# A change to a kernel

A Trainium2 kernel in raw Bass. Each change is traced through the code before it is run; then its result is given, and at the end why.

## The inputs

From the reference program:

~~~python
kernel_name = 'mk_gnn_ffn_d1_gnn_r8_9b589e'
~~~

The reference program's inputs, by name, type and shape:

~~~text
x: float32 [6250, 256]
src: int32 [200000]
dst: int32 [200000]
edge_attr_4: float32 [200000, 4]
edge_attr_8: float32 [200000, 8]
node_vec1: float32 [6250, 1]
L0_gnn_W_sc0: float32 [64, 64]
L0_gnn_W_sc1: float32 [64, 64]
L0_gnn_W_lin1_0: float32 [64, 64]
L0_gnn_W_lin1_1: float32 [64, 64]
L0_gnn_fc_w0: float32 [8, 64]
L0_gnn_fc_w1: float32 [64, 256]
L0_gnn_W_lin2_0: float32 [128, 64]
L0_gnn_W_lin2_1: float32 [128, 64]
L0_ffn_router_w: float32 [8, 256]
L0_ffn_w1: float32 [8, 256, 256]
L0_ffn_b1: float32 [8, 256]
L0_ffn_w2: float32 [8, 256, 256]
L0_ffn_b2: float32 [8, 256]
~~~

## The kernel

This version passes the check below. Parts that the changes do not touch are left out, as marked.

~~~python
from contextlib import ExitStack
import numpy as np
import concourse.bass as bass
from concourse import mybir
F32 = mybir.dt.float32
I32 = mybir.dt.int32
U32 = mybir.dt.uint32
ALU = mybir.AluOpType
ACT = mybir.ActivationFunctionType
AX = mybir.AxisListType
P = 128
N, E = 6250, 200000
MUL, NB, RN = 64, 8, 64
D = 4 * MUL
Y = 2 * D
NT = -(-N // P)
SUBS, QS = 4, 4
WIN = QS * P
GROUP = SUBS * WIN
GT = SUBS * QS
NG = -(-E // GROUP)
BLK = 4
NBLK = -(-NG // BLK)
NGP = NBLK * BLK
EPAD = NGP * GROUP
RANKS = P // SUBS
NE, TOPK = 8, 2
CT = 2
CW = CT * P
NC = -(-NT // CT)
NTP = NC * CT
NPAD = NTP * P
# ... lines 33 to 35 left out
C_S = float(np.float32(np.sin(np.pi / 8.0)))
C_X = float(np.float32(np.cos(np.pi / 8.0)))
INV_M = 1.0 / np.sqrt(MUL)
# ... lines 39 to 43 left out
S_AT, _at = {}, 0
for _d, (_a, _b) in REACH.items():
    S_AT[_d] = _at
    _at += _b - _a
S_COLS = _at
DRIFT = 32
JLOW = -DRIFT
JCOLS = 64 + 2 * DRIFT
def since(eng, sem, value):
    if not isinstance(value, int) or value > 0:
        eng.wait_ge(sem, value)
# ... lines 55 to 57 left out
def by_groups(eng, step):
# ... lines 59 to 61 left out
    with eng.Fori(2, NG // 8) as i:
        for s in range(8):
            step(i, s)
    for s in range(NG % 8):
        step(NG // 8, s)
class Chain:
    def __init__(self, eng, sem):
        self.eng, self.sem, self.count = eng, sem, 0
    def then(self, ins):
# ... lines 71 to 80 stand in the diff
            return ctx.enter_context(nc.sbuf_tensor(name, shape, dt))
        def semw(name):
            return whole.enter_context(nc.semaphore(name))
        zcol = sb("zcol", [P, NTP])
        ident = sb("ident", [P, P])
        ones = sb("ones", [P, P])
        eps_col = sb("eps_col", [P, 1])
        wl2 = sb("wl2", [P, 2, MUL])
        wsc_s = sb("wsc_s", [P, 2, P])
# ... lines 90 to 92 left out
        b1_s = sb("b1_s", [P, NE, 2])
        b2_s = sb("b2_s", [NE, D])
        fc0_s = sb("fc0_s", [48, P])
        fc1_s = sb("fc1_s", [P, D])
        riota = sb("riota", [P, RANKS])
        jota = sb("jota", [P, JCOLS])
        eighth = sb("eighth", [P, NE])
        rank = sb("rank", [P, NG * GT])
        ncol = sb("ncol", [P, NG])
# ... lines 102 to 116 stand in the diff
        with ExitStack() as c1:
            def s1(name, shape, dt=F32):
# ... lines 119 to 138 stand in the diff
            ncol_i = s1("ncol_i", [P, NG], I32)
# ... lines 140 to 194 stand in the diff
                    chain.then(pool.iota(nodes[:, :], [[1, 1]], base=0, channel_multiplier=STEP_NODES, allow_small_or_imprecise_dtypes=True))
# ... lines 196 to 213 stand in the diff
                    for h in range(2):
# ... lines 215 to 314 stand in the diff
            def s2(name, shape, dt=F32):
                return sb(name, shape, dt, c2)
            def sem(name):
                return c2.enter_context(nc.semaphore(name))
            hid = [s2(f"hid{v}", [P, 2, WIN]) for v in range(2)]
            xs = [s2(f"xs{v}", [P, QS, SUBS, D]) for v in range(2)]
            mid = [s2(f"mid{q}", [P, SUBS, Y]) for q in range(QS)]
            eq = s2("eq", [P, GT, RANKS])
            sel = [s2(f"sel{v}", [P, GT, 4, RANKS]) for v in range(2)]
            part = [s2(f"part{k}", [P, Y]) for k in range(8)]
            S = s2("S", [P, S_COLS])
            yT = s2("yT", [P, 4, CW])
            xnT = s2("xnT", [P, CT, D])
            X = [s2(f"X{k}", [P, CT, D]) for k in range(2)]
# ... lines 329 to 348 left out
            pair = c2.enter_context(nc.psum_tensor("pair", [P, 2, 512], F32))
            misc = pair[:, 0, :]
            h_ps = pair[:, 1, :].rearrange("p (m n) -> p m n", m=2)
            e_ps = c2.enter_context(nc.psum_tensor("e_ps", [P, CT, D], F32))
            pool_went_on, dve_went_on, g_went_on = sem("pool_went_on"), sem("dve_went_on"), sem("g_went_on")
            xs_in = [[sem(f"xs_in{v}{q}") for q in range(QS)] for v in range(2)]
            hid_mm, silu_done, w_mm, eq_done, sel_done, mid_done, y_mm, part_done = (
                sem("hid_mm"), sem("silu_done"), sem("w_mm"), sem("eq_done"), sem("sel_done"), sem("mid_done"), sem("y_mm"), sem("part_done"))
            S_done, yT_mm, yT_taken, o_mm, o_taken = sem("S_done"), sem("yT_mm"), sem("yT_taken"), sem("o_mm"), sem("o_taken")
            X_in = [sem(f"X_in{k}") for k in range(2)]
            X_last_in, xnT_in = sem("X_last_in"), sem("xnT_in")
            bn2, var2, std_done, norm_step, tn_done, X_done = sem("bn2"), sem("var2"), sem("std_done"), sem("norm_step"), sem("tn_done"), sem("X_done")
            tnT_mm, tnT_taken, logit_mm, shift_step, shifted, powered, top_step, comb_done = (
                sem("tnT_mm"), sem("tnT_taken"), sem("logit_mm"), sem("shift_step"), sem("shifted"), sem("powered"), sem("top_step"), sem("comb_done"))
            combT_mm, combT_taken, bias_mm, bias_added = sem("combT_mm"), sem("combT_taken"), sem("bias_mm"), sem("bias_added")
            up_mm, gelu_done, down_mm, acc_done = sem("up_mm"), sem("gelu_done"), sem("down_mm"), sem("acc_done")
            out_done = [sem(f"out_done{k}") for k in range(2)]
            out_last = sem("out_last")
            g_const, g_zero, g_cleared, g_in, g_src, g_gather, g_old, g_put = (
                sem("g_const"), sem("g_zero"), sem("g_cleared"), sem("g_in"), sem("g_src"), sem("g_gather"), sem("g_old"), sem("g_put"))
            g_hid, g_silu, g_w, g_sel, g_row, g_sum, g_new, g_dve, g_y_in, g_out = (
# ... lines 370 to 380 left out
            def yT_mms(pe, c, k, half, sources):
                n, begun = 0, False
                for ub in (2 * half, 2 * half + 1):
                    to = misc[:, (ub % 2) * CW:(ub % 2 + 1) * CW]
                    for slot, a, b, at in sources:
                        last = pe.matmul(to[:, a:b], part[slot][:, ub * P:(ub + 1) * P], at, start=not begun, stop=True, skip_group_check=True)
                        begun = True
                last.then_inc(yT_mm, 1)
# ... lines 389 to 425 left out
                        last = pe.matmul(e_ps[:, t, :], g_s[e % 2][:, m, t * P:(t + 1) * P], w2_s[:, e, m, :], start=(m == 0), stop=(m == 1))
                last.then_inc(down_mm, 1)
            def gelus(act, c, e, tiles):
                for m in range(2):
# ... lines 430 to 438 stand in the diff
                last.then_inc(bn2, 1)
                dve.wait_ge(bn2, c + 1)
                dve.sem_inc(dve_went_on, 1)
                for t in range(tiles):
                    last = dve.bn_aggr(mv2[:, t, :], st2[:, t, :])
                last.then_inc(var2, 1)
            def norms(dve, c, xb, tiles):
                dve.reciprocal(rstd2[:, 0:tiles], std2[:, 0:tiles]).then_inc(norm_step, 1)
# ... lines 447 to 451 left out
                dve.tensor_tensor(xb[:, 0:tiles, :], xb[:, 0:tiles, :], tn[:, 0:tiles, :], ALU.add).then_inc(X_done, 1)
            def shifts(dve, c, tiles):
                logit = misc[:, 0:tiles * NE].rearrange("p (t e) -> p t e", e=NE)
                dve.tensor_reduce(top[0][:, 0:tiles], logit, AX.X, ALU.max).then_inc(shift_step, 1)
                dve.wait_ge(shift_step, c + 1)
                dve.tensor_tensor(rest[:, 0:tiles, :], logit, top[0][:, 0:tiles, None].to_broadcast((P, tiles, NE)), ALU.subtract).then_inc(shifted, 1)
            def choose(dve, c, k, tiles):
# ... lines 459 to 487 left out
                dve.tensor_tensor(comb[k][:, 0:tiles, :], pick[0][:, 0:tiles, :], wide(top[2]), ALU.mult).then_inc(comb_done, 1)
            def bias_add(dve, c, xb, tiles):
                dve.tensor_tensor(xb[:, 0:tiles, :], misc[:, 0:tiles * D].rearrange("p (t d) -> p t d", t=tiles), xb[:, 0:tiles, :], ALU.add).then_inc(bias_added, 1)
# ... lines 491 to 502 left out
            def segment(pe, c, acc, lhs, m, first):
                to = acc.rearrange("p (b u) -> p b u", u=MUL)
# ... lines 505 to 513 left out
            def exists(c):
                return not isinstance(c, int) or c >= 0
            with nc.Block() as block:
                @block.sync
                def _(sp):
                    bad = sp.value_load(flag[0:1, 0:1], min_val=0, max_val=1)
                    with sp.If(bad == 0):
                        xt = x.rearrange("(t p) d -> p t d", p=P)
                        ot = out.rearrange("(t p) d -> p t d", p=P)
                        def load_chunk(c, k, j):
                            if isinstance(c, int) and c == LASTC:
                                sp.dma_start(X_last[:, :, :], xt[:, CT * c:NT, :]).then_inc(X_last_in, 16)
                            else:
# ... lines 527 to 533 stand in the diff
                                sp.dma_start(ot[:, CT * c:NT, :], X_last[:, :, :]).then_inc(out_last, 16)
                            else:
                                sp.dma_start(ot[:, bass.ds(CT * c, CT), :], X[k][:, :, :]).then_inc(out_done[k], 16)
                        def step(i, s):
                            g, b, r, half = 8 * i + s, 2 * i + s // 4, s % 4, s // 4
                            if r == 0:
                                if exists(b - 1):
                                    load_chunk(b - 1, 1 - half, i if half else i - 1)
                                if not isinstance(b, int) or 1 <= b < NBLK - 1:
# ... lines 543 to 548 stand in the diff
                            if r == 3 and exists(b - 2):
                                store_chunk(b - 2, half)
                        by_groups(sp, step)
                        load_chunk(LASTC, LASTC % 2, 0)
# ... lines 553 to 557 left out
                    with sp.Else():
                        sp.wait_ge(g_zero, 1)
                        with sp.Fori(0, NTP) as t:
                            sp.dma_start(y_sums[bass.ds(t * P, P), :], part[0][:, :]).then_inc(g_cleared, 16)
                        sp.wait_ge(g_cleared, 16 * NTP)
                        with sp.Fori(0, NBLK) as b:
                            for col in range(BLK * GT):
                                r, q, pos = col // GT, col % GT // SUBS, col % SUBS
                                par, h, n = pos // 2, pos % 2, b * (BLK * GT) + col
                                sp.dma_start(e8_s[0][0:NB, 0:P], e8[bass.ds(b * BLK + r, 1), h, par * NB:(par + 1) * NB, q * P:(q + 1) * P].rearrange("g f e -> (g f) e")).then_inc(g_in, 16)
                                with nc.allow_non_contiguous_dma(reason="one value a partition"):
                                    sp.dma_start(src_s[0][:, 0:1], src[bass.ds(b, 1), :, col:col + 1].rearrange("b p t -> (b p) t")).then_inc(g_src, 16)
                                    sp.dma_start(dcol_i[:, :], dst[:, bass.ds(n, 1)]).then_inc(g_src, 16)
                                sp.dma_start(sh_s[0][:, 0, :], sh[bass.ds(b, 1), :, col * 4:col * 4 + 4].rearrange("b p t -> (b p) t")).then_inc(g_src, 16)
                                sp.wait_ge(g_put, 16 * (n + 1))
                                sp.sem_inc(g_went_on, 1)
                        with sp.Fori(0, NC) as c:
# ... lines 575 to 581 stand in the diff
                            sp.sem_inc(g_went_on, 1)
                @block.gpsimd
                def _(pool):
                    pool.affine_select(out=before[:, :], in_=ones[:, :], compare_op=ALU.is_gt, fill=0.0,
                                       base=0, pattern=[[-1, P]], channel_multiplier=1).then_inc(g_const, 1)
                    def hold(sem, value):
                        pool.wait_ge(sem, value)
                        pool.sem_inc(pool_went_on, 1)
                    bad = pool.value_load(flag[0:1, 0:1], min_val=0, max_val=1)
# ... lines 591 to 605 left out
                    with pool.Else():
                        with pool.Fori(0, NGP * GT) as s:
                            hold(g_src, 48 * (s + 1))
                            pool.indirect_dma_start(xs[0][:, 0, 0, :], None, h_table,
                                                    bass.IndirectOffsetOnAxis(ap=src_s[0][:, 0:1], axis=0)).then_inc(g_gather, 16)
                            hold(g_row, 2 * (s + 1))
                            hold(g_gather, 16 * (s + 1))
                            pool.indirect_dma_start(part[1][:, :], None, y_sums,
                                                    bass.IndirectOffsetOnAxis(ap=row_s[0][:, 0:1], axis=0)).then_inc(g_old, 16)
                            hold(g_new, s + 1)
                            pool.indirect_dma_start(y_sums, bass.IndirectOffsetOnAxis(ap=row_s[1][:, 0:1], axis=0), part[0][:, :], None,
                                                    bounds_check=NPAD - 1, oob_is_err=False).then_inc(g_put, 16)
                        pool.wait_ge(g_put, 16 * NGP * GT)
                @block.scalar
                def _(act):
                    bad = act.value_load(flag[0:1, 0:1], min_val=0, max_val=1)
                    with act.If(bad == 0):
                        def silu(g, v):
                            act.wait_ge(hid_mm, g + 1)
                            since(act, w_mm, 4 * g - 4)
                            act.activation(hid[v][:, :, :], pair[:, :, :], ACT.Silu, scale=HID_SCALE).then_inc(silu_done, 1)
                        def take_part(g, slot, b, r):
                            act.wait_ge(y_mm, 4 * g + 4)
                            since(act, yT_mm, 2 * b if r == 3 else 2 * b - 2)
                            act.copy(part[slot][:, :], y_ps[:, :]).then_inc(part_done, 1)
                        def deviation(c):
                            act.wait_ge(var2, c + 1)
                            act.activation(std2[:, 0:tiles_of(c)], mv2[:, 0:tiles_of(c), 1], ACT.Sqrt, bias=eps_col[:, 0:1]).then_inc(std_done, 1)
# ... lines 634 to 722 left out
                def _(pe):
                    bad = pe.value_load(flag[0:1, 0:1], min_val=0, max_val=1)
                    pe.wait_ge(moe_w_in, 32)
                    with pe.If(bad == 0):
# ... lines 727 to 836 left out
                        pe.wait_ge(o_taken, c)
# ... lines 838 to 847 left out
                        pe.wait_ge(o_taken, c + 1)
# ... lines 849 to 874 left out
                    with pe.Else():
                        with pe.Fori(0, NGP * GT) as s:
                            pe.wait_ge(g_in, 16 * (s + 1))
                            pe.matmul(misc[0:RN, 0:P], fc0_s[0:NB, 0:RN], e8_s[0][0:NB, 0:P], start=True, stop=True).then_inc(g_hid, 1)
# ... lines 879 to 881 left out
                            pe.transpose(h_ps[:, 0, 0:P], S[:, 0:P], ident[:, :]).then_inc(g_sum, 1)
                            pe.wait_ge(g_sel, 3 * s + 3)
                            for c in range(4):
                                last = segment(pe, c, y_ps[:, :], sel[0][:, c, :, :].rearrange("p a r -> p (a r)"), mid[0][:, 0, :], c == 0)
# ... lines 886 to 895 stand in the diff
                            tnT_mms(pe, c, CT)
                            pe.wait_ge(tnT_taken, c + 1)
                            logit_mms(pe, c, 0, CT)
# ... lines 899 to 909 left out
                def _(dve):
                    dve.memset(part[0][:, :], 0.0).then_inc(g_zero, 1)
                    bad = dve.value_load(flag[0:1, 0:1], min_val=0, max_val=1)
                    with dve.If(bad == 0):
                        def compare(g):
                            since(dve, sel_done, 4 * g)
                            dve.tensor_tensor(eq[:, :, :], riota[:, None, :].to_broadcast((P, GT, RANKS)),
                                              rank[:, bass.ds(g * GT, GT)][:, :, None].to_broadcast((P, GT, RANKS)), ALU.is_equal).then_inc(eq_done, 1)
                        def select(g, v, half, r, i, q):
# ... lines 919 to 922 left out
                            since(dve, y_mm, 4 * g + q - 7)
                            at = r * GT + q * SUBS
                            dve.tensor_tensor(sel[v][:, q * SUBS:(q + 1) * SUBS, :, :], eq[:, q * SUBS:(q + 1) * SUBS, None, :].to_broadcast((P, SUBS, 4, RANKS)),
                                              sh_s[half][:, at:at + SUBS, :, None].to_broadcast((P, SUBS, 4, RANKS)), ALU.mult).then_inc(sel_done, 1)
                        def messages(g, v, k, q):
                            dve.wait_ge(w_mm, 4 * g + q + 1)
                            full = not isinstance(g, int) or g < NG - 1
                            dve.wait_ge(xs_in[v][q], 64 * k + 64 if full else 64 * k + 16 * len([p for p in range(SUBS) if g * GROUP + WINDOW_AT[p] * WIN < E]))
                            since(dve, y_mm, 4 * g + q - 3)
# ... lines 932 to 941 stand in the diff
                            if isinstance(c, int) and c == LASTC:
                                dve.wait_ge(X_last_in, 16)
                            else:
                                dve.wait_ge(X_in[k], 16 * j + 16)
                            since(dve, tn_done, c)
                            residuals(dve, c, x_tile(c, k), tiles_of(c))
                        def norm(c, k):
                            dve.wait_ge(std_done, c + 1)
                            since(dve, tnT_mm, c)
# ... lines 951 to 1023 left out
                    with dve.Else():
                        dve.wait_ge(g_const, 1)
                        with dve.Fori(0, NGP * GT) as s:
# ... lines 1027 to 1031 left out
                            dve.tensor_scalar(S[:, 0:P], dcol[:, 0:1].to_broadcast((P, P)), 1.0, None, ALU.mult).then_inc(g_sel, 1)
                            dve.tensor_scalar(row_s[0][:, :], dcol[:, :], 1.0, None, ALU.mult).then_inc(g_row, 1)
# ... lines 1034 to 1039 left out
                            step(3, dve.scalar_tensor_tensor(S[:, 2 * P:3 * P], same, 1.0, before[:, :], ALU.mult, ALU.mult, accum_out=first[:, 0:1]))
                            step(4, dve.tensor_scalar(first[:, 1:2], first[:, 0:1], SKIP, dcol[:, 0:1], ALU.mult, ALU.add))
                            dve.tensor_copy(row_s[1][:, :], first[:, 1:2]).then_inc(g_row, 1)
                            dve.wait_ge(g_w, s + 1)
                            dve.wait_ge(g_gather, 16 * (s + 1))
                            products(dve, w_ps[0][:, 0, 0:1, :], xs[0][:, 0, 0:1, :], mid[0][:, 0:1, :]).then_inc(g_sel, 1)
                            dve.wait_ge(g_sum, 2 * s + 2)
# ... lines 1047 to 1052 stand in the diff
                            dve.wait_ge(std_done, c + 1)
                            norms(dve, c, X[0], CT)
                            dve.wait_ge(logit_mm, c + 1)
                            shifts(dve, c, CT)
# ... lines 1057 to 1067 left out
def kernel(x, src, dst, edge_attr_4, edge_attr_8, node_vec1, L0_gnn_W_sc0, L0_gnn_W_sc1, L0_gnn_W_lin1_0,
# ... lines 1069 to 1072 left out
    def padded(a, rows, value=0):
        a = np.asarray(a)
        out = np.full((rows,) + a.shape[1:], value, a.dtype)
        out[:a.shape[0]] = a
        return out
# ... lines 1078 to 1092 left out
    dst_pad = padded(dst, EPAD, N - 1)
    dst_nat = padded(dst_pad[:NG * GROUP], EPAD + GROUP, NPAD)
    dst_nat[NG * GROUP] = N - 1
    starts = dst_nat[:NG * GROUP + WIN:WIN]
    here = starts[:-1].reshape(NG, SUBS)
    in_place = here[:, WINDOW_AT]
    e8 = padded(edge_attr_8, EPAD).reshape(NGP, 2, 2, P, QS, NB)
    w_sc = [on_diagonal(L0_gnn_W_sc0, L0_gnn_W_sc1), on_diagonal(L0_gnn_W_sc1, L0_gnn_W_sc1)]
# ... lines 1101 to 1107 stand in the diff
        "firsts": np.stack([here, starts[1:].reshape(NG, SUBS)], axis=1),
        "bases": np.concatenate([in_place.reshape(SUBS, NG), in_place.T]),
        "sh": by_block(padded(edge_attr_4, EPAD)),
        "e8": e8.transpose(0, 1, 2, 5, 4, 3).reshape(NGP, 2, 2 * NB, WIN),
        "wlin": np.stack(w_lin, axis=1), "wsc": np.stack(w_sc, axis=1),
        "fc0": on_diagonal(L0_gnn_fc_w0, L0_gnn_fc_w0), "fc1": L0_gnn_fc_w1, "w_l20": L0_gnn_W_lin2_0, "w_l21": L0_gnn_W_lin2_1,
        "router_t": np.asarray(L0_ffn_router_w).T[order].reshape(2, P, NE).transpose(1, 0, 2),
        "w1": np.asarray(L0_ffn_w1)[:, order, :].reshape(NE, 2, P, D).transpose(2, 0, 1, 3),
# ... lines 1116 to 1129 left out
~~~

## The check

Each version is built for the chip and then run in the instruction-level simulator with its race detector on. The run must end, and the outputs must be finite and agree with the reference within bounds. A version can fail by a data race, a semaphore race, a deadlock, NaN or inf, wrong values, a read of memory that it has not written, or a refusal by the build. The simulator fills memory that was never written with NaN and refuses most reads of bytes that still belong to an earlier tile.

## Change 1, to the kernel above

~~~diff
--- before.py
+++ after.py
@@ -71,10 +71,10 @@
         self.count += 1
         ins.then_inc(self.sem, 1)
         self.eng.wait_ge(self.sem, self.count)
-def gnn_moe(nc, x, z, src, dst, dst_nat, firsts, bases, sh, e8, wlin, wsc, fc0, fc1, w_l20, w_l21,
+def gnn_moe(nc, x, z, zt, src, dst, dst_nat, firsts, bases, sh, e8, wlin, wsc, fc0, fc1, w_l20, w_l21,
             router_t, w1, b1, w2, b2, out):
     h_table = nc.dram_tensor("h_table", (NT * P, D), F32, kind="Internal").ap()
-    xnT_d = nc.dram_tensor("xnT_d", (NTP, P, D), F32, kind="Internal").ap()
+    xnT_d = nc.dram_tensor("xnT_d", (NC, P, CT, D), F32, kind="Internal").ap()
     y_sums = nc.dram_tensor("y_sums", (NPAD, Y), F32, kind="Internal").ap()
     with ExitStack() as whole:
         def sb(name, shape, dt=F32, ctx=whole):
@@ -102,15 +102,19 @@
         flag = sb("flag", [1, 1], I32)
         src_s = [sb(f"src_s{k}", [P, BLK * GT], I32) for k in range(2)]
         sh_s = [sb(f"sh_s{k}", [P, BLK * GT, 4]) for k in range(2)]
+        zrow = sb("zrow", [P, CW])
         e8_s = [sb(f"e8_s{v}", [48, WIN]) for v in range(2)]
         src_in = [semw(f"src_in{k}") for k in range(2)]
         sh_in = [semw(f"sh_in{k}") for k in range(2)]
         e8_in = [semw(f"e8_in{v}") for v in range(2)]
         moe_w_in = semw("moe_w_in")
+        zrow_in = semw("zrow_in")
         def load_src(sp, b, half):
             sp.dma_start(src_s[half][:, :], src[bass.ds(b, 1), :, :].rearrange("b p t -> (b p) t")).then_inc(src_in[half], 16)
         def load_sh(sp, b, half):
             sp.dma_start(sh_s[half][:, :, :].rearrange("p t c -> p (t c)"), sh[bass.ds(b, 1), :, :].rearrange("b p t -> (b p) t")).then_inc(sh_in[half], 16)
+        def load_z(sp, c):
+            sp.dma_start(zrow[:, :], z[:, bass.ds(c * CW, CW)].to_broadcast((P, CW))).then_inc(zrow_in, 16)
         def load_e8(sp, g, v):
             for h in range(2):
                 sp.dma_start(e8_s[v][32 * h:32 * h + 2 * NB, :], e8[bass.ds(g, 1), h, :, :].rearrange("g f e -> (g f) e")).then_inc(e8_in[v], 16)
@@ -119,20 +123,22 @@
                 return sb(name, shape, dt, c1)
             def sem(name):
                 return c1.enter_context(nc.semaphore(name))
-            CHUNKS, PER = 7, NT // 7
+            LOADS = [(0, 3), (3, 7), (7, 14), (14, 21), (21, 28), (28, 35), (35, 42), (42, 49)]
+            PAIRS = NC
             X_all = s1("X_all", [P, NT, D])
             st = s1("st", [P, NT, 6])
             mv = s1("mv", [P, NT, 2])
-            rstd = s1("rstd", [P, NT])
+            rz = s1("rz", [P, NT])
             std = s1("std", [P, NT])
             wlin_s = s1("wlin_s", [P, 2, P])
-            xn = [s1(f"xn{u}", [P, D]) for u in range(4)]
-            xnT1 = [s1(f"xnT_all{u}", [P, D]) for u in range(4)]
-            hrow = [s1(f"hrow{u}", [P, D]) for u in range(4)]
-            z_h = s1("z_h", [P, NT])
+            xn = [s1(f"xn{u}", [P, CT, D]) for u in range(3)]
+            xnT_p = [s1(f"xnT_p{u}", [P, CT, D]) for u in range(4)]
+            hrow = [s1(f"hrow{u}", [P, CT, D]) for u in range(4)]
             dst_a = s1("dst_a", [NG, GROUP + 1], I32)
             dst_i = s1("dst_i", [P, NG * GT], I32)
+            dst_f = s1("dst_f", [NG, GROUP + 1])
             diff = s1("diff", [NG, GROUP])
+            base_bf = s1("base_bf", [P, NG, SUBS])
             base_i = s1("base_i", [NG, 2, SUBS], I32)
             base_f = s1("base_f", [NG, 2, SUBS])
             base_b = s1("base_b", [P, NG, SUBS], I32)
@@ -140,55 +146,65 @@
             nodes = s1("nodes", [P, 1])
             off = s1("off", [P, NG])
             bad = s1("bad", [P, 8])
-            tps = [c1.enter_context(nc.psum_tensor(f"tps{u}", [P, 512], F32)) for u in range(2)]
-            lin_ps = [c1.enter_context(nc.psum_tensor(f"lin_ps{u}", [P, 512], F32)) for u in range(2)]
+            tps = [c1.enter_context(nc.psum_tensor(f"tps{u}", [P, CT, D], F32)) for u in range(2)]
+            lin_ps = [c1.enter_context(nc.psum_tensor(f"lin_ps{u}", [P, CT, D], F32)) for u in range(2)]
             flag_ps = c1.enter_context(nc.psum_tensor("flag_ps", [P, 512], F32))
-            x_in = [sem(f"x_in{c}") for c in range(CHUNKS)]
+            x_in = [sem(f"x_in{c}") for c in range(len(LOADS))]
             w_in, wl_in, z_in, dst_in, base_in = sem("w_in"), sem("wl_in"), sem("z_in"), sem("dst_in"), sem("base_in")
-            pool_const, pool_step = sem("pool_const"), sem("pool_step")
+            pool_const, pool_step, check_step = sem("pool_const"), sem("pool_step"), sem("check_step")
             dve_step, bn_done, var_ready, std_ready = sem("dve_step"), sem("bn_done"), sem("var_ready"), sem("std_ready")
-            const_ready, z_ready = sem("const_ready"), sem("z_ready")
+            const_ready, w_scaled = sem("const_ready"), sem("w_scaled")
             xn_ready, tr_ready, xnT_ready, lin_ready, h_ready = (
                 sem("xn_ready"), sem("tr_ready"), sem("xnT_ready"), sem("lin_ready"), sem("h_ready"))
             h_out = [sem(f"h_out{u}") for u in range(4)]
             xnT_out = [sem(f"xnT_out{u}") for u in range(4)]
             bad_ready, bad_ps = sem("bad_ready"), sem("bad_ps")
+            def pair_tiles(p):
+                return min(CT, NT - CT * p)
+            def load_of(t):
+                return next(c for c, (a, b) in enumerate(LOADS) if a <= t < b)
             with nc.Block() as block:
                 @block.sync
                 def _(sp):
                     sp.dma_start(dst_a[:, :], bass.AP(dst_nat.tensor, 0, [[GROUP, NG], [1, GROUP + 1]])).then_inc(dst_in, 16)
                     sp.dma_start(base_i[:, :, :], firsts).then_inc(dst_in, 16)
-                    xt = x.rearrange("(t p) d -> p t d", p=P)
-                    for c in range(CHUNKS):
-                        sp.dma_start(X_all[:, c * PER:(c + 1) * PER, :], xt[:, c * PER:(c + 1) * PER, :]).then_inc(x_in[c], 16)
                     sp.dma_start(dst_i[:, :], dst[:, 0:NG * GT]).then_inc(base_in, 16)
                     sp.dma_start(base_b[:, :, :].rearrange("p g j -> p (g j)"),
                                  bases.rearrange("j g -> (j g)")[None, 0:NG * SUBS].to_broadcast((P, NG * SUBS))).then_inc(base_in, 16)
                     for j in range(SUBS):
                         sp.dma_start(ncol_i[j * RANKS:(j + 1) * RANKS, :],
                                      bases[SUBS + j:SUBS + j + 1, :].to_broadcast((RANKS, NG))).then_inc(base_in, 16)
-                    for k in range(2):
-                        load_src(sp, k, k)
-                        load_sh(sp, k, k)
-                        load_e8(sp, k, k)
-                    for t in range(NT):
-                        u = t % 4
-                        sp.wait_ge(xnT_ready, t + 1)
-                        sp.dma_start(xnT_d[t, :, :], xnT1[u][:, :]).then_inc(xnT_out[u], 16)
-                        if t == NT - 1:
-                            sp.dma_start(xnT_d[NT, :, :], xnT1[u][:, :]).then_inc(xnT_out[u], 16)
-                        sp.wait_ge(h_ready, t + 1)
-                        sp.dma_start(h_table[t * P:(t + 1) * P, :], hrow[u][:, :]).then_inc(h_out[u], 16)
+                    for p in range(PAIRS):
+                        u, n = p % 4, pair_tiles(p)
+                        sp.wait_ge(xnT_ready, p + 1)
+                        sp.dma_start(xnT_d[p, :, 0:n, :], xnT_p[u][:, 0:n, :]).then_inc(xnT_out[u], 16)
+                        if n < CT:
+                            sp.dma_start(xnT_d[p, :, n:CT, :], xnT_p[u][:, 0:CT - n, :]).then_inc(xnT_out[u], 16)
+                        sp.wait_ge(h_ready, p + 1)
+                        sp.dma_start(h_table.rearrange("(t p) d -> p t d", p=P)[:, CT * p:CT * p + n, :], hrow[u][:, 0:n, :]).then_inc(h_out[u], 16)
+                        if p == PAIRS // 2:
+                            for k in range(2):
+                                load_src(sp, k, k)
+                                load_sh(sp, k, k)
+                                load_e8(sp, k, k)
+                            load_z(sp, 0)
                     for u in range(4):
-                        sp.wait_ge(h_out[u], 16 * len(range(u, NT, 4)))
-                        sp.wait_ge(xnT_out[u], 16 * (len(range(u, NT, 4)) + (u == (NT - 1) % 4)))
+                        sp.wait_ge(h_out[u], 16 * len(range(u, PAIRS, 4)))
+                        sp.wait_ge(xnT_out[u], 16 * (len(range(u, PAIRS, 4)) + (u == (PAIRS - 1) % 4)))
                 @block.gpsimd
                 def _(pool):
+                    xt = x.rearrange("(t p) d -> p t d", p=P)
+                    for c, (a, b) in enumerate(LOADS[:3]):
+                        pool.dma_start(X_all[:, a:b, :], xt[:, a:b, :]).then_inc(x_in[c], 16)
                     chain = Chain(pool, pool_step)
                     chain.then(pool.memset(ident[:, :], 0.0))
                     pool.memset(ones[:, :], 1.0)
                     chain.then(pool.affine_select(out=ident[:, :], in_=ident[:, :], compare_op=ALU.not_equal, fill=1.0,
                                                   base=0, pattern=[[-1, P]], channel_multiplier=1))
+                    pool.sem_inc(pool_const, 1)
+                    for c, (a, b) in enumerate(LOADS):
+                        if c >= 3:
+                            pool.dma_start(X_all[:, a:b, :], xt[:, a:b, :]).then_inc(x_in[c], 16)
                     chain.then(pool.iota(riota[:, :], [[1, RANKS]], base=0, channel_multiplier=0, allow_small_or_imprecise_dtypes=True))
                     chain.then(pool.iota(jota[:, :], [[1, JCOLS]], base=JLOW, channel_multiplier=0, allow_small_or_imprecise_dtypes=True))
                     chain.then(pool.iota(eighth[:, :], [[-1, NE]], base=NE, channel_multiplier=0, allow_small_or_imprecise_dtypes=True))
@@ -196,18 +212,72 @@
                     for j in range(SUBS):
                         chain.then(pool.iota(off[j * RANKS:(j + 1) * RANKS, :], [[-STEP_NODES, NG]], base=0, channel_multiplier=1,
                                              allow_small_or_imprecise_dtypes=True))
-                    pool.sem_inc(pool_const, 1)
-                    pool.wait_ge(x_in[CHUNKS - 1], 16)
+                    chain.then(pool.memset(bad[:, :], 0.0))
+                    pool.wait_ge(dst_in, 16 * 2)
+                    pool.tensor_copy(base_f[:, :, :], base_i[:, :, :])
+                    chain.then(pool.tensor_copy(dst_f[:, :], dst_a[:, :]))
+                    chain.then(pool.tensor_tensor(diff[:, :], dst_f[:, 1:GROUP + 1], dst_f[:, 0:GROUP], ALU.subtract))
+                    chain.then(pool.tensor_scalar(diff[:, :], diff[:, :], 0.0, None, ALU.is_lt))
+                    n = GROUP // 2
+                    while n > 1:
+                        chain.then(pool.tensor_tensor(diff[:, 0:n], diff[:, 0:n], diff[:, n:2 * n], ALU.add))
+                        n //= 2
+                    chain.then(pool.tensor_tensor(bad[0:NG, 0:1], diff[:, 0:1], diff[:, 1:2], ALU.add))
+                    chain.then(pool.tensor_tensor(bad[0:NG, 2:3], base_f[:, 0, 0:1], nodes[0:NG, :], ALU.subtract))
+                    chain.then(pool.tensor_tensor(diff[:, 0:SUBS], base_f[:, 1, :], base_f[:, 0, :], ALU.subtract))
+                    chain.then(pool.tensor_scalar(diff[:, 0:SUBS], diff[:, 0:SUBS], float(RANKS - 1), None, ALU.is_gt))
+                    chain.then(pool.tensor_tensor(diff[:, 0:2], diff[:, 0:2], diff[:, 2:4], ALU.add))
+                    chain.then(pool.tensor_tensor(bad[0:NG, 1:2], diff[:, 0:1], diff[:, 1:2], ALU.add))
+                    chain.then(pool.tensor_scalar(bad[:, 3:4], bad[:, 2:3], float(DRIFT - 1), None, ALU.is_gt))
+                    chain.then(pool.tensor_scalar(bad[:, 5:6], bad[:, 2:3], float(-DRIFT), None, ALU.is_lt))
+                    chain.then(pool.tensor_tensor(bad[:, 0:1], bad[:, 0:1], bad[:, 1:2], ALU.add))
+                    chain.then(pool.tensor_tensor(bad[:, 3:4], bad[:, 3:4], bad[:, 5:6], ALU.add))
+                    pool.tensor_tensor(bad[:, 4:5], bad[:, 0:1], bad[:, 3:4], ALU.add).then_inc(bad_ready, 1)
+                    pool.wait_ge(base_in, 16 * 6)
+                    chain.then(pool.tensor_copy(base_bf[:, :, :], base_b[:, :, :]))
+                    chain.then(pool.tensor_copy(rank[:, :], dst_i[:, :]))
+                    for q in range(QS):
+                        to = rank[:, :].rearrange("p (g q j) -> p g q j", q=QS, j=SUBS)[:, :, q, :]
+                        pool.tensor_tensor(to, to, base_bf[:, :, :], ALU.subtract)
+                    chain.then(pool.tensor_copy(ncol[:, :], ncol_i[:, :]))
+                    pool.tensor_tensor(ncol[:, :], ncol[:, :], off[:, :], ALU.add)
+                    pool.wait_ge(x_in[len(LOADS) - 1], 16)
                     pool.dma_start(w1_s[:, :, :, :], w1).then_inc(moe_w_in, 16)
                     pool.dma_start(w2_s[:, :, :, :], w2).then_inc(moe_w_in, 16)
                 @block.scalar
                 def _(act):
-                    act.dma_start(zcol[:, :], z).then_inc(z_in, 16)
+                    act.dma_start(zcol[:, :], zt).then_inc(z_in, 16)
                     act.dma_start(wlin_s[:, :, :], wlin).then_inc(w_in, 16)
                     act.dma_start(wsc_s[:, :, :], wsc).then_inc(wl_in, 16)
                     act.dma_start(wl2[:, 0, :], w_l20).then_inc(wl_in, 16)
                     for h in range(2):
                         act.dma_start(wl2[(1 - h) * MUL:(2 - h) * MUL, 1, :], w_l21[h * MUL:(h + 1) * MUL, :]).then_inc(wl_in, 16)
+                    act.wait_ge(w_in, 16)
+                    act.mul(wlin_s[:, :, :], wlin_s[:, :, :], float(INV_M)).then_inc(w_scaled, 1)
+                    act.wait_ge(const_ready, 1)
+                    def deviation(c):
+                        a, b = LOADS[c]
+                        act.wait_ge(var_ready, c + 1)
+                        act.activation(std[:, a:b], mv[:, a:b, 1], ACT.Sqrt, bias=eps_col[:, 0:1]).then_inc(std_ready, 1)
+                    def h_of(p):
+                        u, n = p % 4, pair_tiles(p)
+                        act.wait_ge(lin_ready, p + 1)
+                        since(act, h_out[u], 16 * (p // 4))
+                        act.copy(hrow[u][:, 0:n, :], lin_ps[p % 2][:, 0:n, :]).then_inc(h_ready, 1)
+                    deviation(0)
+                    done = 1
+                    for p in range(PAIRS):
+                        u, n = p % 4, pair_tiles(p)
+                        while done < len(LOADS) and done <= load_of(CT * p + n - 1) + 1:
+                            deviation(done)
+                            done += 1
+                        act.wait_ge(tr_ready, p + 1)
+                        since(act, lin_ready, p - 3)
+                        since(act, xnT_out[u], 16 * (p // 4))
+                        act.copy(xnT_p[u][:, 0:n, :], tps[p % 2][:, 0:n, :]).then_inc(xnT_ready, 1)
+                        if p > 0:
+                            h_of(p - 1)
+                    h_of(PAIRS - 1)
                     act.dma_start(router_s[:, :, :], router_t).then_inc(wl_in, 16)
                     act.dma_start(b1_s[:, :, :], b1).then_inc(wl_in, 16)
                     act.dma_start(b2_s[:, :], b2).then_inc(wl_in, 16)
@@ -215,100 +285,63 @@
                         act.dma_start(fc0_s[32 * h:32 * h + 2 * NB, :], fc0).then_inc(wl_in, 16)
                     for h in range(2):
                         act.dma_start(fc1_s[h * RN:(h + 1) * RN, :], fc1).then_inc(wl_in, 16)
+                    act.mul(wsc_s[:, :, :], wsc_s[:, :, :], float(INV_M * C_S))
                     act.wait_ge(wl_in, 16 * 11)
-                    act.mul(wsc_s[:, :, :], wsc_s[:, :, :], float(INV_M * C_S))
                     act.mul(wl2[0:MUL, 0, :], wl2[0:MUL, 0, :], OUT_SCALE)
                     act.mul(wl2[MUL:P, 0, :], wl2[MUL:P, 0, :], OUT_SCALE * INV_SQRT3)
                     act.mul(wl2[:, 1, :], wl2[:, 1, :], OUT_SCALE)
-                    act.wait_ge(const_ready, 1)
-                    def deviation(c):
-                        act.wait_ge(var_ready, c + 1)
-                        act.activation(std[:, c * PER:(c + 1) * PER], mv[:, c * PER:(c + 1) * PER, 1], ACT.Sqrt, bias=eps_col[:, 0:1]).then_inc(std_ready, 1)
-                    def h_of(t):
-                        u = t % 4
-                        act.wait_ge(lin_ready, t + 1)
-                        since(act, h_out[u], 16 * (t // 4))
-                        act.activation(hrow[u][:, :], lin_ps[t % 2][:, 0:D], ACT.Copy, scale=z_h[:, t:t + 1]).then_inc(h_ready, 1)
-                    deviation(0)
-                    act.wait_ge(z_ready, 1)
-                    for t in range(NT):
-                        u = t % 4
-                        if t % PER == 0 and t // PER + 1 < CHUNKS:
-                            deviation(t // PER + 1)
-                        act.wait_ge(tr_ready, t + 1)
-                        since(act, lin_ready, t - 3)
-                        since(act, xnT_out[u], 16 * (t // 4))
-                        act.copy(xnT1[u][:, :], tps[t % 2][:, 0:D]).then_inc(xnT_ready, 1)
-                        if t > 1:
-                            h_of(t - 2)
-                    h_of(NT - 2)
-                    h_of(NT - 1)
                 @block.tensor
                 def _(pe):
                     pe.wait_ge(pool_const, 1)
-                    pe.wait_ge(w_in, 16)
-                    def lin(t):
-                        u = t % 4
-                        pe.wait_ge(xnT_ready, t + 1)
-                        since(pe, h_ready, t - 1)
-                        for b in range(2):
-                            last = pe.matmul(lin_ps[t % 2][:, b * P:(b + 1) * P], xnT1[u][:, b * P:(b + 1) * P], wlin_s[:, b, :], start=True, stop=True)
+                    pe.wait_ge(w_scaled, 1)
+                    def lin(p):
+                        pe.wait_ge(xnT_ready, p + 1)
+                        since(pe, h_ready, p - 1)
+                        for t in range(pair_tiles(p)):
+                            for b in range(2):
+                                last = pe.matmul(lin_ps[p % 2][:, t, b * P:(b + 1) * P], xnT_p[p % 4][:, t, b * P:(b + 1) * P], wlin_s[:, b, :], start=True, stop=True)
                         last.then_inc(lin_ready, 1)
-                    for t in range(NT):
-                        pe.wait_ge(xn_ready, t + 1)
-                        since(pe, xnT_ready, t - 1)
-                        for b in range(2):
-                            last = pe.transpose(tps[t % 2][:, b * P:(b + 1) * P], xn[t % 4][:, b * P:(b + 1) * P], ident[:, :])
+                    for p in range(PAIRS):
+                        pe.wait_ge(xn_ready, p + 1)
+                        since(pe, xnT_ready, p - 1)
+                        for t in range(pair_tiles(p)):
+                            for b in range(2):
+                                last = pe.transpose(tps[p % 2][:, t, b * P:(b + 1) * P], xn[p % 3][:, t, b * P:(b + 1) * P], ident[:, :])
                         last.then_inc(tr_ready, 1)
-                        if t > 0:
-                            lin(t - 1)
-                    lin(NT - 1)
-                    pe.wait_ge(bad_ready, 1)
-                    pe.matmul(flag_ps[0:1, 0:1], bad[:, 4:5], ones[:, 0:1], start=True, stop=True).then_inc(bad_ps, 1)
+                        if p > 0:
+                            lin(p - 1)
+                        if p == PAIRS // 2:
+                            pe.wait_ge(bad_ready, 1)
+                            pe.matmul(flag_ps[0:1, 0:1], bad[:, 4:5], ones[:, 0:1], start=True, stop=True).then_inc(bad_ps, 1)
+                    lin(PAIRS - 1)
                 @block.vector
                 def _(dve):
                     chain = Chain(dve, dve_step)
                     dve.memset(eps_col[:, :], EPS).then_inc(const_ready, 1)
-                    chain.then(dve.memset(bad[:, :], 0.0))
-                    dve.wait_ge(z_in, 16)
-                    dve.tensor_scalar(z_h[:, :], zcol[:, 0:NT], float(INV_M), None, ALU.mult).then_inc(z_ready, 1)
-                    dve.wait_ge(dst_in, 16 * 2)
-                    dve.tensor_copy(base_f[:, :, :], base_i[:, :, :])
-                    chain.then(dve.tensor_tensor(diff[:, :], dst_a[:, 1:GROUP + 1], dst_a[:, 0:GROUP], ALU.subtract))
-                    chain.then(dve.tensor_reduce(bad[0:NG, 0:1], diff[:, :], AX.X, ALU.min))
-                    dve.wait_ge(pool_const, 1)
-                    dve.tensor_tensor(bad[0:NG, 2:3], base_f[:, 0, 0:1], nodes[0:NG, :], ALU.subtract)
-                    chain.then(dve.tensor_tensor(diff[:, 0:SUBS], base_f[:, 1, :], base_f[:, 0, :], ALU.subtract))
-                    chain.then(dve.tensor_reduce(bad[0:NG, 1:2], diff[:, 0:SUBS], AX.X, ALU.max))
-                    dve.tensor_scalar(bad[:, 0:1], bad[:, 0:1], 0.0, None, ALU.is_lt)
-                    dve.tensor_scalar(bad[:, 1:2], bad[:, 1:2], float(RANKS - 1), None, ALU.is_gt)
-                    dve.tensor_scalar(bad[:, 3:4], bad[:, 2:3], float(DRIFT - 1), None, ALU.is_gt)
-                    chain.then(dve.tensor_scalar(bad[:, 5:6], bad[:, 2:3], float(-DRIFT), None, ALU.is_lt))
-                    chain.then(dve.tensor_tensor(bad[:, 0:1], bad[:, 0:1], bad[:, 1:2], ALU.add))
-                    chain.then(dve.tensor_tensor(bad[:, 3:4], bad[:, 3:4], bad[:, 5:6], ALU.add))
-                    dve.tensor_tensor(bad[:, 4:5], bad[:, 0:1], bad[:, 3:4], ALU.add).then_inc(bad_ready, 1)
                     def stats(c):
                         dve.wait_ge(x_in[c], 16)
-                        for t in range(c * PER, (c + 1) * PER):
+                        for t in range(*LOADS[c]):
                             last = dve.bn_stats(st[:, t, :], X_all[:, t, :])
                         last.then_inc(bn_done, 1)
                         dve.wait_ge(bn_done, c + 1)
-                        for t in range(c * PER, (c + 1) * PER):
+                        for t in range(*LOADS[c]):
                             last = dve.bn_aggr(mv[:, t, :], st[:, t, :])
                         last.then_inc(var_ready, 1)
                     stats(0)
-                    for c in range(CHUNKS):
-                        if c + 1 < CHUNKS:
+                    dve.wait_ge(z_in, 16)
+                    for c, (a, b) in enumerate(LOADS):
+                        if c + 1 < len(LOADS):
                             stats(c + 1)
                         dve.wait_ge(std_ready, c + 1)
-                        chain.then(dve.reciprocal(rstd[:, c * PER:(c + 1) * PER], std[:, c * PER:(c + 1) * PER]))
-                        for t in range(c * PER, (c + 1) * PER):
-                            since(dve, tr_ready, t - 3)
-                            dve.tensor_scalar(xn[t % 4][:, :], X_all[:, t, :], mv[:, t, 0:1], rstd[:, t:t + 1], ALU.subtract, ALU.mult).then_inc(xn_ready, 1)
-                    dve.wait_ge(base_in, 16 * 6)
-                    dve.tensor_tensor(rank[:, :].rearrange("p (g q j) -> p g q j", q=QS, j=SUBS), dst_i[:, :].rearrange("p (g q j) -> p g q j", q=QS, j=SUBS),
-                                      base_b[:, :, None, :].to_broadcast((P, NG, QS, SUBS)), ALU.subtract)
-                    dve.tensor_tensor(ncol[:, :], ncol_i[:, :], off[:, :], ALU.add)
+                        chain.then(dve.reciprocal(rz[:, a:b], std[:, a:b]))
+                        chain.then(dve.tensor_tensor(rz[:, a:b], rz[:, a:b], zcol[:, a:b], ALU.mult))
+                        for t in range(a, b):
+                            p = t // CT
+                            if t % CT == 0:
+                                since(dve, tr_ready, p - 2)
+                            last = dve.tensor_scalar(xn[p % 3][:, t % CT, :], X_all[:, t, :], mv[:, t, 0:1], rz[:, t:t + 1], ALU.subtract, ALU.mult)
+                            if t % CT == pair_tiles(p) - 1:
+                                last.then_inc(xn_ready, 1)
                     dve.wait_ge(bad_ps, 1)
                     dve.tensor_scalar(flag[:, :], flag_ps[0:1, 0:1], 0.0, None, ALU.is_gt)
         with ExitStack() as c2:
@@ -430,9 +463,7 @@
                     last = act.activation(g_s[e % 2][:, m, 0:tiles * P], h_ps[:, m, 0:tiles * P], ACT.Gelu, bias=b1_s[:, e, m:m + 1])
                 last.then_inc(gelu_done, 1)
             def residuals(dve, c, xb, tiles):
-                for t in range(tiles):
-                    last = dve.scalar_tensor_tensor(xb[:, t, :], misc[:, t * D:(t + 1) * D], zcol[:, bass.ds(CT * c + t, 1)], xb[:, t, :], ALU.mult, ALU.add)
-                last.then_inc(o_taken, 1)
+                dve.tensor_tensor(xb[:, 0:tiles, :], misc[:, 0:tiles * D].rearrange("p (t d) -> p t d", t=tiles), xb[:, 0:tiles, :], ALU.add).then_inc(o_taken, 1)
                 dve.wait_ge(o_taken, c + 1)
                 for t in range(tiles):
                     last = dve.bn_stats(st2[:, t, :], xb[:, t, :])
@@ -527,7 +558,7 @@
                                 since(sp, out_done[k], 16 * j)
                                 sp.dma_start(X[k][:, :, :], xt[:, bass.ds(CT * c, CT), :]).then_inc(X_in[k], 16)
                             since(sp, o_mm, c)
-                            sp.dma_start(xnT[:, :, :], xnT_d[bass.ds(CT * c, CT), :, :].rearrange("t p f -> p t f")).then_inc(xnT_in, 16)
+                            sp.dma_start(xnT[:, :, :], xnT_d[bass.ds(c, 1), :, :, :].rearrange("c p t f -> p (c t) f")).then_inc(xnT_in, 16)
                         def store_chunk(c, k):
                             sp.wait_ge(acc_done, NE * c + NE)
                             if isinstance(c, int) and c == LASTC:
@@ -543,6 +574,9 @@
                                     sp.wait_ge(mid_done, 16 * b)
                                     load_src(sp, b + 1, 1 - half)
                                     load_sh(sp, b + 1, 1 - half)
+                            if r == 1 and exists(b - 1):
+                                sp.wait_ge(S_done, b)
+                                load_z(sp, b)
                             if not isinstance(g, int) or g + 2 < NG:
                                 sp.wait_ge(hid_mm, g + 1)
                                 load_e8(sp, g + 2, s % 2)
@@ -575,7 +609,7 @@
                             for t in range(CT):
                                 sp.dma_start(part[t][:, :], y_sums[bass.ds((CT * c + t) * P, P), :]).then_inc(g_y_in, 16)
                             sp.dma_start(X[0][:, :, :], x.rearrange("(t p) d -> p t d", p=P)[:, bass.ds(CT * c, CT), :]).then_inc(g_y_in, 16)
-                            sp.dma_start(xnT[:, :, :], xnT_d[bass.ds(CT * c, CT), :, :].rearrange("t p f -> p t f")).then_inc(g_y_in, 16)
+                            sp.dma_start(xnT[:, :, :], xnT_d[bass.ds(c, 1), :, :, :].rearrange("c p t f -> p (c t) f")).then_inc(g_y_in, 16)
                             sp.wait_ge(acc_done, NE * c + NE)
                             sp.dma_start(out.rearrange("(t p) d -> p t d", p=P)[:, bass.ds(CT * c, CT), :], X[0][:, :, :]).then_inc(g_out, 16)
                             sp.wait_ge(g_out, 16 * c + 16)
@@ -886,10 +920,11 @@
                             last.then_inc(g_sum, 1)
                         with pe.Fori(0, NC) as c:
                             pe.wait_ge(g_y_in, 64 * c + 64)
+                            pe.wait_ge(S_done, c + 1)
                             for half in range(2):
                                 if half:
                                     pe.wait_ge(yT_taken, 2 * c + 1)
-                                yT_mms(pe, c, 0, half, [(t, t * P, (t + 1) * P, ident[:, :]) for t in range(CT)])
+                                yT_mms(pe, c, 0, half, [(t, t * P, (t + 1) * P, S[:, t * P:(t + 1) * P]) for t in range(CT)])
                             pe.wait_ge(yT_taken, 2 * c + 2)
                             o_mms(pe, c, CT)
                             pe.wait_ge(tn_done, c + 1)
@@ -932,10 +967,12 @@
                             products(dve, w_ps[q % 2][:, :, :, :].rearrange("p a h n -> p (a h) n"), xs[v][:, q, :, :], mid[q][:, :, :]).then_inc(mid_done, 1)
                         def place(c):
                             since(dve, yT_mm, 2 * c)
+                            dve.wait_ge(zrow_in, 16 * c + 16)
                             for d in reached(c):
                                 a, b = REACH[d]
                                 lo = a - STEP_NODES * d - JLOW
-                                last = dve.tensor_scalar(S[:, S_AT[d]:S_AT[d] + b - a], jota[:, lo:lo + b - a], ncol[:, bass.ds(BLK * c + d, 1)], None, ALU.is_equal)
+                                last = dve.scalar_tensor_tensor(S[:, S_AT[d]:S_AT[d] + b - a], jota[:, lo:lo + b - a], ncol[:, bass.ds(BLK * c + d, 1)],
+                                                                zrow[:, a:b], ALU.is_equal, ALU.mult)
                             last.then_inc(S_done, 1)
                         def residual(c, k, j):
                             dve.wait_ge(o_mm, c + 1)
@@ -1047,6 +1084,9 @@
                             dve.wait_ge(g_old, 16 * (s + 1))
                             dve.tensor_tensor(part[0][:, :], part[1][:, :], y_ps[:, :], ALU.add).then_inc(g_new, 1)
                         with dve.Fori(0, NC) as c:
+                            for t in range(CT):
+                                last = dve.tensor_scalar(S[:, t * P:(t + 1) * P], ident[:, :], zcol[:, bass.ds(CT * c + t, 1)], None, ALU.mult)
+                            last.then_inc(S_done, 1)
                             dve.wait_ge(o_mm, c + 1)
                             dve.wait_ge(g_y_in, 64 * c + 64)
                             residuals(dve, c, X[0], CT)
@@ -1101,7 +1141,8 @@
     w_lin = [on_diagonal(L0_gnn_W_lin1_0, L0_gnn_W_lin1_1), on_diagonal(L0_gnn_W_lin1_1, L0_gnn_W_lin1_1)]
     arrays = {
         "x": padded(x, NPAD)[:, order],
-        "z": padded(node_vec1, NPAD).reshape(NTP, P).T,
+        "z": padded(node_vec1, NPAD).reshape(1, NPAD),
+        "zt": padded(node_vec1, NPAD).reshape(NTP, P).T,
         "src": by_block(padded(src, EPAD)),
         "dst": np.moveaxis(by_tile(dst_pad), 1, 0).reshape(P, NGP * GT),
         "dst_nat": dst_nat,
~~~

### Trace

1. The diff in order.
 - Signature, `xnT_d`: new input `zt`; `xnT_d` becomes (NC, P, CT, D).
 - Whole-kernel scope: new `zrow` [P, 256], semaphore `zrow_in`, helper `load_z`.
 - Phase-one tensors: `LOADS`, pairs of tiles, `rz`, three `xn`, four `xnT_p` and `hrow`, `dst_f`, `base_bf`; `tps` and `lin_ps` [P, 2, 256]; semaphores `check_step`, `w_scaled`.
 - sync: x loads leave; per-pair stores of `xnT_d` and `h_table`; first src/sh/e8/z loads at p == 12.
 - gpsimd: x loads, the sortedness check, `rank`, `ncol`.
 - scalar: `wlin_s` scaled, the pair loop moved ahead of the later weight DMAs, and the `wsc_s` multiply moved across the `wl_in` wait.
 - tensor and vector: loops by pair, flag matmul at the middle, z folded into `rz`.
 - Phase two: `residuals` without z, `xnT` load by pair, `load_z` per block, `place` multiplies by `zrow`, fallback `S` scaled by `zcol`.
 - Host: `z` as a row, `zt` as columns.

2. Layout of `xnT_d`. NT = 49, NTP = 50, NC = 25. Pair p writes `xnT_d[p, :, 0:n, :]`; p = 0 and p = 12 have n = 2, and p = 24 has n = 1, then writes `n:CT` from tile 0 of the same buffer. All rows are written, and the reader's `"c p t f -> p (c t) f"` gives [P, 2, D]. This closes.

3. PSUM. `tps` and `lin_ps` are 2*256*4 = 2048 bytes, one bank each; five banks with `flag_ps`. Four matmuls with `start=True` write disjoint columns and none accumulates onto another, so clearing bits, which the Trainium skill's PSUM page says does not clear data, is harmless. Reuse: pair p waits `xnT_ready >= p-1`, so pair p-2 has been copied from `tps[p%2]`. `lin(p)` waits `h_ready >= p-1`, the same distance. Closed.

4. SBUF rings. `xn[p % 3]` at p = 3 waits `tr_ready >= 1`, meaning pair 0 was transposed; at p = 24 it waits for 22, pair 21. `xnT_p[p%4]` at p = 4 waits `lin_ready >= 1` and `xnT_out[0] >= 16`, covering matmul and store of pair 0. At p = 24, `xnT_out[0] >= 96` covers pairs 0 to 20. `hrow` waits the same way on `h_out`. Last waits: u = 0 has 7 pairs, with one extra increment for pair 24, matching `(PAIRS-1) % 4 == 0`. Closed.

5. Could the scalar loop deadlock with vector? Vector runs stats(0), stats(1), then waits `std_ready >= 1`. Scalar does deviation(0), then at p = 0 (last tile 1, load 0) deviation(1), whose `var_ready >= 2` follows from stats(1). Pair 1 covers tiles 2 and 3, load_of(3) = 1, so deviation(2) needs stats(2), which vector issues before its wait for load 1. Before it, vector needs only load 0's normalisation, whose `tr_ready` thresholds are nonpositive for p = 0 and 1. At the end deviation(7) stops the loop at 8. No cycle appears.

6. gpsimd check. `dst_f` is a float copy, chained; `diff` halves from 1024 down to n = 2, leaving two columns that are added. `bad` was zeroed before, so partitions beyond 98 hold zero; all are elementwise ops in SBUF. Does `base_f` have an unlabelled completion? It precedes a chained copy on the same engine, on the same partitions, and the chain waits for that later copy; each core keeps its own 16 partitions in sequence. `rank` updates touch a separate q stride each. `pool_const` is raised after the `ident` chain; `nodes` and `off` are now consumed by gpsimd itself. Closed.

7. The scalar DMA waits. Before, the order was eleven DMAs incrementing `wl_in`, then `act.wait_ge(wl_in, 16 * 11)`, then `act.mul(wsc_s...)`. Count: wsc 1, wl2 3, router/b1/b2 3, fc0 2, fc1 2 = 11, so the threshold is unchanged. Now the order is `act.dma_start(wsc_s[:, :, :], wsc).then_inc(wl_in, 16)`, the pair loop, the remaining DMAs, then `act.mul(wsc_s[:, :, :], wsc_s[:, :, :], float(INV_M * C_S))`, and only afterwards `act.wait_ge(wl_in, 16 * 11)`. The multiply reads and rewrites bytes that the DMA writes.

8. Is the `wsc_s` DMA ordered before that multiply by another wait? Scalar's earlier waits are `w_in >= 16` (the `wlin_s` DMA), `const_ready`, `var_ready`, `tr_ready`, `lin_ready`, `xnT_out` and `h_out`. `wl_in` is waited on nowhere before the multiply, and the other engines' printed phase-one code never waits on it, so no path is transitive. `w_in` comes from a DMA issued earlier on the same queue, and the Trainium skill's DMA page says that even one queue gives no completion order between DMAs; only the full semaphore count shows that the data landed. The long pair loop makes the DMA finish in time in practice, but nothing orders it. All lines of this scalar block are printed around the diff, so no unseen wait stands there. The finding is an unordered DMA write against an engine read and write of `wsc_s`. The other three multiplies on `wl2` stand after the wait and are ordered.

9. `wlin_s` scaling: `w_in` is waited before, and tensor waits `w_scaled`. The `eps_col` read follows `const_ready`. Closed.

10. `zrow`. Loads: 0 in phase one, then b = 1 to 24 at r == 1; g = 97 is b = 24, r = 1, so the last is issued. Columns 24*256 to 6400 equal NPAD. `place(c)` waits `16*c+16`; the reload waits `S_done >= b`. Writer and reader alternate. Where `place` stands in the vector order is among the left-out lines, so deadlock there cannot be judged fully.

11. Fallback: `S` scaled in each trip follows the previous trip's later waits such as `logit_mm`, after tensor read `S`; tensor waits `S_done >= c+1`. z now enters before the linear map and the output map, both linear, so values agree.

12. Weighing: the multiply on `wsc_s` ahead of its wait is on every schedule an access unordered with a DMA write, in phase one, and a race detector should report it whether or not the bytes arrived. If timing kept values right, that still counts as a failure. The forecast is a data race on `wsc_s`, with the unseen position of `place` a lesser doubt.

Verdict before the run: it fails with a data race (chance of passing: 6 in 100).

### Result

The version failed with a data race.

~~~text
RaceCondition: Single-core race (core 0)
READ(wsc_s) without proper synchronization with prior op WRITE(wsc_s) that updates wl_in to 16, but this READ only waited on wl_in >= 0. The prior op is SDMA packets on HWDGE queue of Activation (qActDynamicHW) engines 0,1,2,3,4,5,6,7,8,9,10,11,12,13,14,15 (#2 on engine 0).
Prior Instruction I-282 : ACT DMACopy out=[dt.float32@wsc_s_set:[[256, 128], [1, 256]]] in=[dt.float32@in_wsc_set:[[256, 128], [1, 256]]] queue=qActDynamicHW mode=Copy oob_is_err=True cce_op=AluOpType.bypass single_packet=False ant_dge_precooked=True  update:S[wl_in]+=16
Current Instruction I-475 : ACT Activation out=[dt.float32@wsc_s_set:[[256, 128], [1, 256]]] in=[dt.float32@wsc_s_set:[[256, 128], [1, 256]], 0, 0.04783542826771736, 0] func=ActivationFunctionType.Identity 
~~~

## Trying a fix

Steps 7 and 8 already found this fault. I-282 is the scalar queue's load of `wsc_s`, which raises `wl_in` by 16; I-475 is the `act.mul` on `wsc_s`, whose scale 0.0478 is `INV_M * C_S`, issued with `wl_in >= 0`. The multiply has to stand after `act.wait_ge(wl_in, 16 * 11)`.

~~~diff
--- before.py
+++ after.py
@@ -286,6 +286,6 @@
                     for h in range(2):
                         act.dma_start(fc1_s[h * RN:(h + 1) * RN, :], fc1).then_inc(wl_in, 16)
+                    act.wait_ge(wl_in, 16 * 11)
                     act.mul(wsc_s[:, :, :], wsc_s[:, :, :], float(INV_M * C_S))
-                    act.wait_ge(wl_in, 16 * 11)
                     act.mul(wl2[0:MUL, 0, :], wl2[0:MUL, 0, :], OUT_SCALE)
                     act.mul(wl2[MUL:P, 0, :], wl2[MUL:P, 0, :], OUT_SCALE * INV_SQRT3)
~~~

The full count of 176 covers all eleven loads that raise `wl_in`, the one of `wsc_s` among them, so the multiply reads landed bytes. All eleven are issued before the wait, so the swap adds no deadlock. What remains is a second fault that the first one hid: the unlabelled gpsimd operations on `rank` and `base_f`, or the unseen place of `place` in the vector order against `load_z`. Chance of passing: 84 in 100.

The patched version passed the check.

The run confirms that waiting for all eleven loads before the multiply of `wsc_s` removes the race. The patch cures the fault and gives up only the multiply's overlap with the loads still in flight. "has to stand after" is too strong: a semaphore of the `wsc_s` load's own would also order it. "What remains is a second fault" was a risk only, and the check found none. The patched version was not run on a chip.

## Why change 1 failed

The deciding rule is in the Trainium skill's DMA page: landed data is known only from the full completion count, and one queue does not order completions. Eleven loads share `wl_in`, so only 16 * 11 proves them all. In the original kernel that wait stood ahead of the multiply and protected it.

By that page a chip is exposed too: a late DMA would leave unscaled weights, or stale ones would be scaled. The long pair loop may make that unlikely, but it orders nothing, and no version was run on a chip.

The trace in hindsight. The forecast was right. Steps 7 and 8 decided it: eleven increments counted, the multiply found above the wait, and every other scalar wait excluded. Step 10 left the place of `place` in the vector order open because those lines are not printed; the patched version keeps that code and ends in the simulator, which settles the deadlock doubt there only. Step 8's remark that the loop lets the DMA finish in time is a guess, not run.

To carry over. When an edit reorders lines around a wait that covers several loads, list for every moved engine instruction which DMA writes its operands, and check that a full-count wait on that DMA's semaphore still comes before it, on its own engine or through another engine's signal.
